# A change to a kernel

A Trainium2 kernel in Tile. Each change is traced through the code before it is run; then its result is given, and at the end why.

## The inputs

From the reference program:

~~~python
kernel_name = 'mk_decoder_preln_d1_seqx_r2_2b562a'
~~~

The reference program's inputs, by name, type and shape:

~~~text
x: float32 [2, 2048, 512]
ctx_1024: float32 [2, 128, 512]
mask_SxS2_bk0: bool [2048, 128]
L0_attn_w_fc: float32 [512, 512]
L0_attn_w_proj: float32 [512, 512]
L0_attn_ln_g: float32 [512]
L0_attn_ln_b: float32 [512]
L0_xattn_Wq: float32 [512, 1024]
L0_xattn_Wk: float32 [512, 1024]
L0_xattn_Wv: float32 [512, 1024]
L0_xattn_Wo: float32 [1024, 512]
L0_ffn_gate_w: float32 [512, 32]
L0_ffn_shared_gate_w: float32 [512, 1024]
L0_ffn_shared_up_w: float32 [512, 1024]
L0_ffn_shared_down_w: float32 [1024, 512]
L0_ffn_routed_gate_w: float32 [32, 512, 1024]
L0_ffn_routed_up_w: float32 [32, 512, 1024]
L0_ffn_routed_down_w: float32 [32, 1024, 512]
~~~

## The kernel

This version passes the check below. Parts that the changes do not touch are left out, as marked.

~~~python
import concourse.bass as bass
import concourse.tile as tile
from concourse import mybir
from contextlib import ExitStack, contextmanager
from itertools import chain, cycle
from concourse.bass import ds
F32 = mybir.dt.float32
FR = mybir.dt.float32r
BF = mybir.dt.bfloat16
I32 = mybir.dt.int32
U32 = mybir.dt.uint32
U8 = mybir.dt.uint8
A = mybir.AluOpType
AF = mybir.ActivationFunctionType
AX = mybir.AxisListType
EN = mybir.EngineType
PSUM = bass.MemoryType.PSUM
DRAM = bass.MemoryType.DRAM
T = 4096
C = 512
E = 32
FI = 1024
EPS = 1e-5
FLT_MAX = 3.4028234663852886e38
CAP = [448, 384] + [256] * 5 + [192] * 4 + [128] * 13 + [64] * 8
BLOCKS = [-(-c // 128) for c in CAP]
BASE = [sum(BLOCKS[:r]) for r in range(E)]
NB = sum(BLOCKS)
NOV = 64
NBLK = NB + NOV
PAIRS = 3
def f32(ap):
    return ap.bitcast(F32)
class Ctx:
    SLOTS = {"A": 8, "B": 8, "C": 6, "D": 6, "E": 4, "F": 8, "G": 4, "H": 3, "I": 2, "J": 2, "K": 2}
    def __init__(self, tc, stack):
        self.tc, self.nc = tc, tc.nc
        enter = stack.enter_context
        self.c = enter(tc.tile_pool(name="c", bufs=1))
        self.sm = enter(tc.tile_pool(name="sm", bufs=3))
        self.raw = enter(tc.tile_pool(name="raw", bufs=6))
        self.W = enter(tc.tile_pool(name="W", bufs=45))
        self.a = enter(tc.tile_pool(name="a", bufs=1))
        self.ps = enter(tc.tile_pool(name="ps", bufs=2, space=PSUM))
    def tile(self, tag, name, dt=F32, shape=(128, 512)):
        return self.a.tile(list(shape), dt, name=name, tag=tag, bufs=self.SLOTS[tag])
    def piece(self, name, shape=(128, 512)):
        return self.W.tile(list(shape), FR, name=name, tag="W")
    def bank(self, tag, name, shape=(128, 512)):
        return self.ps.tile(list(shape), F32, name=name, tag=tag)
    def small(self, name, n=1, dt=F32, bufs=3):
        return self.sm.tile([128, n], dt, name=name, tag=name, bufs=bufs)
    def after(self, *instructions):
        stack = ExitStack()
        for i in instructions:
            stack.enter_context(self.tc.issue_after(i.ins))
        return stack
@contextmanager
def later(g, n):
    g.tc.cur_priority += n
    yield
    g.tc.cur_priority -= n
def split(g, hi, lo, src, lo_engine=None, hi_engine=None):
    if isinstance(lo_engine, cycle):
        lo_engine = next(lo_engine)
    if hi_engine is None:
        g.nc.scalar.copy(hi, src)
    else:
        hi_engine.tensor_copy(hi, src)
    (lo_engine or g.nc.vector).tensor_tensor(lo, src, f32(hi), A.subtract)
def split_steps(g, dram, hi, lo, lo_engine=None):
    for k in range(len(hi)):
        at = 0
        for h, l in zip(hi[k], lo[k]):
            n = h.shape[-1]
            raw = g.raw.tile([128, n], F32, name="raw", tag="raw")
            g.nc.sync.dma_start(raw[:], dram[k * 128:(k + 1) * 128, at:at + n])
            split(g, h, l, raw[:], lo_engine)
            at += n
        if at > 256 or k % 2:
            yield
def weight_steps(g, dram, nk, width, name, lo_engine=None):
    hi, lo = ([[g.piece(name + z)[:] for _ in range(width // 512)] for _ in range(nk)] for z in "hl")
    yield from split_steps(g, dram, hi, lo, lo_engine)
    return hi, lo
def part(w, k, c):
    return w[k][c // 4][:, c % 4 * 128:c % 4 * 128 + 128]
def run(steps):
    try:
        while True:
            next(steps)
    except StopIteration as end:
        return end.value
def rstd(g, var, n, name):
    nc = g.nc
    ve, r0, t, r = (g.small(name + z, n) for z in ("v", "p", "t", "r"))
    nc.vector.tensor_scalar(ve[:], var, EPS, None, A.add)
    g.pow = nc.gpsimd.tensor_tensor(r0[:], ve[:], g.mhalf[:, 0:n], A.pow)
    nc.vector.scalar_tensor_tensor(t[:], r0[:], -0.5, ve[:], A.mult, A.mult)
    nc.vector.tensor_tensor(t[:], t[:], r0[:], A.mult)
    nc.vector.scalar_tensor_tensor(r[:], t[:], 1.5, r0[:], A.add, A.mult)
    return r
def ln_stats(g, xs, name):
    nc = g.nc
    n = len(xs)
    mv = g.sm.tile([128, n, 2], F32, name=name + "m", tag=name + "m")
    for i, x in enumerate(xs):
        s6 = g.small(name + "s", 6)
        nc.vector.bn_stats(s6[:], x)
        nc.vector.bn_aggr(mv[:, i, :], s6[:])
        yield
    return mv, rstd(g, mv[:, :, 1], n, name)
def normalise(g, out, x, mv, rs, i):
    return g.nc.vector.tensor_scalar(out, x, mv[:, i, 0:1], rs[:, i:i + 1], A.subtract, A.mult)
def three(terms):
    (wh, wl), (xh, xl) = terms
    return (wl, xh), (wh, xl), (wh, xh)
def context_steps(g, ctxT, wk, wv, wq, wo, kst, vst):
    nc = g.nc
    pool = nc.gpsimd
# ... lines 121 to 162 left out
def stage0(g, x, wfcT, wpT, lnT, x1, background):
    nc = g.nc
    NT = T // 512
    LAG = 7
    gb = g.c.tile([128, 2, 4], F32, name="gb")
# ... lines 168 to 170 left out
    def prep(t):
        rows = [slice(t * 512 + s * 128, t * 512 + s * 128 + 128) for s in range(4)]
        xt = [g.tile("G", "xt") for _ in rows]
# ... lines 174 to 176 left out
        mv = g.sm.tile([128, 4, 2], F32, name="am", tag="am")
# ... lines 178 to 182 left out
        ve, r0, tt, rs, of = (g.small("a" + z, 8) for z in "vptro")
# ... lines 184 to 195 left out
        for i, v in enumerate(xt):
            y = g.tile("C", "y")
# ... lines 198 to 212 left out
    def prep_head(t, h):
        pt = g.bank("P4", "pt")
        for s in range(4):
            nc.tensor.transpose(pt[:, s * 128:(s + 1) * 128], ys[t][s][:, h * 128:(h + 1) * 128], g.ident)
        g.q = nc.scalar.activation(pt[:], pt[:], AF.Identity, bias=gb[:, 1, h:h + 1], scale=gb[:, 0, h:h + 1])
        qh, ql = g.tile("E", "qh", FR), g.tile("F", "ql", FR)
        split(g, qh[:], ql[:], pt[:])
        qs[t, h] = (qh, ql)
    run(prep(0))
    steps = weight_steps(g, wfcT, 4, 512, "kw", cycle((nc.vector, nc.gpsimd)))
# ... lines 223 to 230 left out
    def av(t, h, kt):
# ... lines 232 to 240 left out
        oT[h] = g.tile("D", "oT")
# ... lines 242 to 244 left out
        for s in range(4):
            rows = x1[t * 512 + s * 128:t * 512 + s * 128 + 128, :]
            b = g.tile("IJ"[s % 2] if t < NT - 1 else "G", "b")
# ... lines 248 to 253 left out
    steps = [(t, h, kt) for t in range(NT) for h in range(4) for kt in range(16)]
    marks = []
    for i, (t, h, kt) in enumerate(steps):
# ... lines 257 to 273 left out
        if i >= LAG:
            av(*steps[i - LAG])
        r = g.tile("K", "rl")
        m0 = nc.scalar.activation(r[:], s[:], AF.Relu)
        apart = i % 8 in (1, 3, 5, 6, 7)
        p = g.tile("H", "p") if apart else s
        m1 = nc.vector.tensor_tensor(p[:], s[:], r[:], A.mult)
        marks = [m0, m1]
        if (t, h, kt) == (NT - 1, 2, 0):
            g.marks = marks
        ph, pl = g.tile("A", "ph", FR), g.tile("B", "pl", FR)
        split(g, ph[:], pl[:], p[:], nc.gpsimd if apart else None, nc.vector if i % 8 == 2 else None)
        P[t, h, kt] = (ph, pl)
    run(background)
    for st in steps[len(steps) - LAG:]:
        av(*st)
def place(t):
    at = t // 4 * 4 + t % 2 * 2 + t % 4 // 2
    return slice(at * 256, at * 256 + 256)
def stage1(g, x1, mask, kst, vst, gate, x2, zT, zF, xs, ef, background):
    nc = g.nc
    NT = T // 256
    yT, Q, PP, PT, V, Z = {}, {}, {}, {}, {}, {}
    def transposed(rows, name, tags="BBEF", banks=("P4", "P4")):
        hi, lo = [], []
        for c in range(2):
            pt = g.bank(banks[c], "tr", (128, 2, 256))
            for k in range(2):
                for s in range(2):
                    nc.tensor.transpose(pt[:, k, s * 128:(s + 1) * 128], rows[s][:, (2 * c + k) * 128:(2 * c + k + 1) * 128], g.ident)
            hi.append(g.tile(tags[c], name + "h", FR, (128, 2, 256)))
            lo.append(g.tile(tags[2 + c], name + "l", FR, (128, 2, 256)))
            split(g, hi[c][:], lo[c][:], pt[:])
        return hi, lo
    def prep(t):
        xt = []
        for s in range(2):
            v = g.raw.tile([128, 512], F32, name="xt", tag="raw")
            nc.sync.dma_start(v[:], x1[t * 256 + s * 128:t * 256 + s * 128 + 128, :])
            xt.append(v)
        mk = g.a.tile([128, 2, 128], U8, name="mk", tag="mk", bufs=2)
# ... lines 315 to 320 left out
        m = g.a.tile([128, 2, 128], F32, name="m", tag="m", bufs=2)
# ... lines 322 to 329 left out
    gw = g.tile("C", "gw", FR, (128, 4, 2 * E))
    graw = g.raw.tile([128, 4, E], F32, name="graw", tag="raw")
    nc.sync.dma_start(graw[:], gate)
    split(g, gw[:, :, 0:E], gw[:, :, E:2 * E], graw[:])
    def load_k(b, q4):
        for p in (2 * q4, 2 * q4 + 1):
            nc.sync.dma_start(f32(kt[p][:]), kst[b, :, p, :, :])
    def load_v(b, q4):
        nc.sync.dma_start(f32(vt[q4][:]), vst[b, :, 2 * q4:2 * q4 + 2, :, :])
# ... lines 339 to 341 left out
    def queries(t, q4):
        hi, lo, m = yT[t]
# ... lines 344 to 351 left out
        qh, ql = g.tile("J", "qh", FR, (128, 2, 256)), g.tile("K", "ql", FR, (128, 2, 256))
        split(g, qh[:], ql[:], o[:])
        Q[t, q4] = (qh, ql)
    def scores(t, q4):
# ... lines 356 to 358 left out
        for s in range(2):
# ... lines 360 to 364 left out
            e = g.tile("A", "e")
# ... lines 366 to 380 left out
    def turn(t, q4):
        e = PP.pop((t, q4))
        PT[t, q4] = []
        for i in range(2):
            pt = g.bank("P4", "pt", (128, 2, 256))
            for h in range(2):
                for s in range(2):
                    hs = slice((2 * i + h) * 128, (2 * i + h + 1) * 128)
                    nc.tensor.transpose(pt[:, h, s * 128:(s + 1) * 128], e[s][:, hs], g.ident)
            p2 = g.tile("HB"[i], "ph", FR, (128, 2, 256)), g.tile("IA"[i], "pl", FR, (128, 2, 256))
            split(g, p2[0][:], p2[1][:], pt[:])
            PT[t, q4].append(p2)
    def values(t, q4, h):
        p2 = PT[t, q4]
        if h == 0:
            V[t, q4] = g.raw.tile([128, 2, 256], F32, name="v", tag="raw")
        v = V[t, q4]
        av = g.bank("P2", "av", (128, 2, 256))
        for i in range(2):
            for n, x_ in enumerate(p2[i][::-1]):
                nc.tensor.matmul(av[:, i, :], vt[q4][:, i, h, :], x_[:, h, :], start=n == 0, stop=n == 1)
        at, other = slice(64 * h, 64 * h + 64), slice(64 - 64 * h, 128 - 64 * h)
        nc.scalar.copy(v[at], av[other])
        nc.vector.tensor_tensor(v[at], av[at], v[at], A.add)
        if h == 0:
            return
        del PT[t, q4]
        vh, vl = g.tile("C", "vh", FR, (128, 2, 256)), g.tile("D", "vl", FR, (128, 2, 256))
        split(g, vh[:], vl[:], v[:], nc.gpsimd)
        V[t, q4] = (vh, vl)
    def outputs(t, q4):
        if q4 == 0:
            Z[t] = [g.bank("P1", "wo") for _ in range(2)]
        v2 = V.pop((t, q4))
        for s in range(2):
            for i in range(2):
                p = 2 * q4 + i
                for n, (w, y) in enumerate(three((wo2, v2))):
                    nc.tensor.matmul(Z[t][s][:], y[:, i, s * 128:(s + 1) * 128], w[p][0], start=p == 0 and n == 0, stop=p == 7 and n == 2)
    def finish(t):
        z = []
        rows = [slice(t * 256 + s * 128, t * 256 + s * 128 + 128) for s in range(2)]
        for s in range(2):
            v = g.tile("G", "xr")
            nc.sync.dma_start(v[:], x1[rows[s], :])
            z.append(v)
        yield
        for s, o in enumerate(Z.pop(t)):
            nc.vector.tensor_tensor(z[s][:], o[:], z[s][:], A.add)
            nc.sync.dma_start(x2[rows[s], :], z[s][:])
        yield
        mv, rs = run(ln_stats(g, [v[:] for v in z], "b"))
        for i, v in enumerate(z):
            normalise(g, v[:], v[:], mv, rs, i)
        yield
        z2 = transposed(z, "z", "BBEF" if t < NT - 2 else "JJKK")
        for i in range(2):
            for c in range(2):
                nc.sync.dma_start(zT[i, :, 2 * c:2 * c + 2, place(t)], f32(z2[i][c][:]))
        with later(g, 40):
            for c in range(2):
                v = g.tile("F", "zf", F32, (128, 2, 256))
                nc.gpsimd.tensor_tensor(v[:], f32(z2[0][c][:]), f32(z2[1][c][:]), A.add)
                nc.sync.dma_start(zF[:, 2 * c:2 * c + 2, place(t)], v[:])
        yield
        lt = g.bank("P4", "lt", (2 * E, 256))
# ... lines 447 to 451 left out
        ls = g.a.tile([2 * E, 256], F32, name="ls", tag="ls", bufs=1)
# ... lines 453 to 457 left out
        l = g.sm.tile([128, 2, E], F32, name="l", tag="l", bufs=2)
        nc.vector.tensor_copy(l[:], lg[:, :, E:2 * E])
        nc.vector.tensor_tensor(l[:], lg[:, :, 0:E], l[:], A.add)
        m8 = g.sm.tile([128, 2, 8], F32, name="m8", tag="m8")
        i8 = g.sm.tile([128, 2, 8], U32, name="i8", tag="i8")
        for s in range(2):
            nc.vector.max(m8[:, s, :], l[:, s, :])
            nc.vector.max_index(i8[:, s, :], m8[:, s, :], l[:, s, :])
        nc.vector.tensor_copy(ef[:, 2 * t:2 * t + 2], i8[:, :, 0])
        sg = g.small("sg", 2)
        nc.scalar.activation(sg[:], m8[:, :, 0], AF.Exp, scale=-1.0)
        nc.vector.tensor_scalar(sg[:], sg[:], 1.0, None, A.add)
        nc.vector.reciprocal(sg[:], sg[:])
        for s in range(2):
            nc.scalar.activation(z[s][:], z[s][:], AF.Copy, scale=sg[:, s:s + 1])
            nc.sync.dma_start(xs[rows[s], :], z[s][:])
    steps = [(t, q4) for t in range(NT) for q4 in range(4)]
    pre, post = {}, {}
    def at(i):
        return steps[i] if 0 <= i < len(steps) else None
    def go(d, k, make):
        if 0 <= k < NT:
            if k not in d:
                d[k] = make(k)
            next(d[k], None)
    for _ in range(2):
        go(pre, 1, prep)
    queries(0, 0)
    for i in range(4 * NT + 12):
        if at(i):
            scores(*at(i))
            if at(i)[0] == NT // 2 - 1:
                load_k(1, i % 4)
        if at(i - 2):
            turn(*at(i - 2))
        if at(i - 3):
            values(*at(i - 3), 0)
        if at(i + 1):
            queries(*at(i + 1))
        if at(i - 5):
            outputs(*at(i - 5))
        if at(i - 3):
            values(*at(i - 3), 1)
            if at(i - 3)[0] == NT // 2 - 1:
                load_v(1, at(i - 3)[1])
        if i % 4 != 1:
            go(pre, (i + 2) // 4 + 1, prep)
        for after in (7, 8, 8, 9, 10, 11):
            if i >= after and (i - after) % 4 == 0:
                go(post, (i - after) // 4, finish)
        for _ in range({4 * NT - 2: 5, 4 * NT - 1: 3, 4 * NT: 2}.get(i, i > 4 * NT)):
            next(background, None)
    run(background)
def bc(ap, axis, n):
    k = ap.shape[-1]
    return ap.unsqueeze(axis).to_broadcast([128, n, k] if axis == 1 else [128, k, n])
def route(g, ef, tab, tri, ids, plan, idx):
    nc = g.nc
    V = nc.vector
    room = []
    def small(name, dt=F32, n=E):
        if not room or room[-1][1] + n > 512:
            room.append([g.W.tile([128, 512], F32, name="small", tag="W"), 0])
        v, at = room[-1]
        room[-1][1] += n
        return v[:, at:at + n].bitcast(dt)
    def big(name, tag="K"):
        return g.tile(tag, "R_" + name, BF, (128, E, E))
    def table(name, a, b, op, c=None, op2=None, tag="K"):
        w = big(name, tag)
        V.tensor_tensor(w[:], a, b, op)
        if c is not None:
            V.tensor_tensor(w[:], w[:], c, op2)
        return w
    def total(out, w):
        V.tensor_reduce(out, w, AX.X, A.add)
    consts = g.a.tile([128, 256], F32, name="consts", tag="m", bufs=2)
# ... lines 535 to 537 left out
    tri32 = g.tile("K", "tri32", F32, (128, 256))
    nc.sync.dma_start(tri32[:], tri)
    trib = g.tile("K", "trib", BF, (128, 256))
# ... lines 541 to 543 left out
    pos, cnt = ([g.W.tile([128, 16, E], F32, name=n, tag="W") for _ in range(2)] for n in ("pos", "cnt"))
# ... lines 545 to 595 left out
    for hf in range(2):
# ... lines 597 to 599 left out
        sel = g.tile("K", "sel", F32, (128, 16, E))
        past = g.tile("K", "past", F32, (128, 16, E))
# ... lines 602 to 614 left out
    pi, hi = small("pi", I32), small("hi", I32)
# ... lines 616 to 633 left out
PRODUCTS = {1: (0, "A11", "B11"), 2: (0, "A12", "B21"), 3: (2, "S4", "B22"), 4: (1, "A22", "T4"),
            5: (2, "S1", "T1"), 6: (1, "S2", "T2"), 7: (1, "S3", "T3")}
TURN = (1, 6, 5, 7, 2, 4, 3)
INPUTS = {"A11": "EEEE", "S2": "FFFF", "S1": "FFFF", "S3": "AAAA", "A12": "AAAA", "A22": "BBBB", "S4": "BBBB"}
def sums(g, zF, G, out):
    nc = g.nc
    for n in "1234":
        out["S" + n] = []
    for j in range(2):
        a = {}
        for half in range(2):
            for c in range(2):
                a[half, c] = v = g.W.tile([128, 512], F32, name="zs", tag="W")
                at = G * 1024 + half * 512
                nc.sync.dma_start(v[:], zF[:, 2 * c + j, at:at + 512])
        yield
        s3, s1, s2, s4 = a[1, 0], a[1, 1], a[0, 0], a[0, 1]
        nc.gpsimd.tensor_tensor(s1[:], s1[:], s3[:], A.add)
        nc.gpsimd.tensor_tensor(s3[:], s2[:], s3[:], A.subtract)
        yield
        nc.gpsimd.tensor_tensor(s2[:], s1[:], s2[:], A.subtract)
        nc.gpsimd.tensor_tensor(s4[:], s4[:], s2[:], A.subtract)
        for n, v in zip("1234", (s1, s2, s3, s4)):
            out["S" + n].append(v)
        yield
def shared_weights(g, sgu, p, w, engines):
    nc = g.nc
    engines = cycle(engines)
    def load(src):
        v = g.raw.tile([128, 512], F32, name="raw", tag="raw")
        nc.sync.dma_start(v[:], src)
        return v
    def put(name, v):
        w[name] = g.piece("swh"), g.piece("swl")
        split(g, w[name][0][:], w[name][1][:], v[:], next(engines))
    def minus(out, x, y):
        nc.gpsimd.tensor_tensor(out[:], x[:], y[:], A.subtract)
    b11 = load(sgu[p, 0])
    put("B11", b11)
    yield
    b12, b22 = load(sgu[p, 1]), load(sgu[p, 3])
    minus(b11, b12, b11)
    t2 = g.raw.tile([128, 512], F32, name="raw", tag="raw")
    minus(t2, b22, b11)
    put("T2", t2)
    yield
    put("T1", b11)
    yield
    minus(b12, b22, b12)
    put("T3", b12)
    yield
    b21 = load(sgu[p, 2])
    put("B21", b21)
    yield
    minus(b21, b21, t2)
    put("T4", b21)
    yield
    put("B22", b22)
    yield
def down_weights(g, wd, p, w):
    for c in range(2):
        raw = g.raw.tile([128, 512], F32, name="raw", tag="raw")
        g.nc.sync.dma_start(raw[:], wd[(2 * p + c) * 128:(2 * p + c + 1) * 128, :])
        w[c] = g.piece("dwh"), g.piece("dwl")
        split(g, w[c][0][:], w[c][1][:], raw[:], (g.nc.gpsimd, g.nc.vector)[c])
        yield
def load_z(g, zT, Z, SUM, G, name):
    tags = iter(INPUTS[name])
    Z[name] = o = []
    for j in range(2):
        o.append([g.tile(next(tags), "z", FR) for _ in range(2)])
        if name[0] == "S":
            split(g, o[j][0][:], o[j][1][:], SUM[name][j][:], g.nc.gpsimd)
            continue
        at = G * 1024 + (int(name[1]) - 1) * 512
        for i in range(2):
            g.nc.sync.dma_start(f32(o[j][i][:]), zT[i, :, (int(name[2]) - 1) * 2 + j, at:at + 512])
def shared_start(g, zT, zF, sgu, first):
    w, Z, SUM = first
    weights, parts = shared_weights(g, sgu, 0, w, (g.nc.gpsimd,)), sums(g, zF, 0, SUM)
    def several(steps, n):
        for _ in range(n):
            next(steps)
            yield
    yield from several(weights, 1)
    load_z(g, zT, Z, SUM, 0, "A11")
    yield from several(parts, 3)
    yield from several(weights, 1)
    yield from several(parts, 3)
    load_z(g, zT, Z, SUM, 0, "S2")
    yield from several(weights, 1)
    load_z(g, zT, Z, SUM, 0, "S1")
    yield
    for n in ("S3", "A12", "A22", "S4"):
        yield from several(weights, 1)
        load_z(g, zT, Z, SUM, 0, n)
def shared(g, zT, zF, x2, out, first, sgu, wd, routing, rest, rest_weights):
    nc = g.nc
    NG = T // 1024
    w, Z, SUM = first
    H, ACC = {}, {}
    def rows(G, half, s):
        at = (4 * G + s // 2 * 2 + half) * 256 + s % 2 * 128
        return slice(at, at + 128)
    def up(G, p, w, between):
        banks = [[g.bank(tag, "gu") for _ in range(2)] for tag in ("P1", "P2", "P3")]
        begun = set()
        P1, U2, U3 = ([None, None] for _ in range(3))
        new = []
        def gate_or_up(x, v, s, half, c):
            if x == 0:
                nc.scalar.activation(s[:], v, AF.Silu)
                return
            nc.vector.tensor_tensor(s[:], v, s[:], A.mult)
            hh, hl = g.tile("C", "hh", FR), g.tile("D", "hl", FR)
            split(g, hh[:], hl[:], s[:])
            H[G, p, half, c] = hh, hl
        for n in TURN:
            at, a, b = PRODUCTS[n]
            for x in range(2):
                o = banks[at][x]
                for j in range(2):
                    wj = [v[:, x * 256 + j * 128:x * 256 + j * 128 + 128] for v in w[b]]
                    for m, (y, z) in enumerate(three((wj, [v[:] for v in Z[a][j]]))):
                        nc.tensor.matmul(o[:], y, z, start=(at, x) not in begun, stop=j == 1 and m == 2, skip_group_check=True)
                        begun.add((at, x))
                if n == 1:
                    P1[x] = g.tile("G", "p1")
                    nc.scalar.copy(P1[x][:], o[:])
                elif n == 6:
                    U2[x] = g.tile("H", "u2")
                    nc.vector.tensor_tensor(U2[x][:], o[:], P1[x][:], A.add)
                elif n == 7:
                    U3[x] = g.tile("I", "u3")
                    nc.vector.tensor_tensor(U3[x][:], o[:], P1[x][:], A.add)
                    nc.vector.tensor_tensor(U3[x][:], banks[2][x][:], U3[x][:], A.add)
                    if x == 0:
                        gate_or_up(0, U3[0][:], U3[0], 1, 1)
                    else:
                        gate_or_up(1, U3[1][:], U3[0], 1, 1)
                elif n == 2:
                    if x == 0:
                        new.append(g.tile("H", "s"))
                    gate_or_up(x, o[:], new[0], 0, 0)
                elif n == 4:
                    nc.vector.tensor_tensor(P1[x][:], o[:], P1[x][:], A.add)
                    gate_or_up(x, P1[x][:], P1[0], 1, 0)
                elif n == 3:
                    nc.vector.tensor_tensor(U2[x][:], o[:], U2[x][:], A.add)
                    gate_or_up(x, U2[x][:], U2[0], 0, 1)
            between(a)
    def down(G, p, w, half, s):
        o = g.bank("P4", "d")
        for c in range(2):
            for n, (v, y) in enumerate(three(([z[:] for z in w[c]], H[G, p, half, c]))):
                nc.tensor.matmul(o[:], y[:, s * 128:(s + 1) * 128], v, start=c == 0 and n == 0, stop=c == 1 and n == 2)
        r = rows(G, half, s)
        if p == 0:
            ACC[half, s] = g.W.tile([128, 512], F32, name="acc", tag="W")
            nc.sync.dma_start(ACC[half, s][:], x2[r, :])
        b = ACC[half, s]
        nc.vector.tensor_tensor(b[:], o[:], b[:], A.add)
        if p == PAIRS - 1:
            nc.sync.dma_start(out[r, :], b[:])
    steps = [(G, p) for G in range(NG) for p in range(PAIRS)]
    before, parts = [], None
    for n, (G, p) in enumerate(steps):
        last = n + 1 == len(steps)
        if p == PAIRS - 2 and G + 1 < NG:
            parts = sums(g, zF, G + 1, SUM)
        wn = {}
        ahead = chain(down_weights(g, wd, p, w), rest_weights if last else shared_weights(g, sgu, steps[n + 1][1], wn, (nc.vector, nc.gpsimd)))
        def between(a):
            for _ in range(2):
                next(ahead, None)
            if parts:
                next(parts, None)
            if p == PAIRS - 1 and G + 1 < NG:
                load_z(g, zT, Z, SUM, G + 1, a)
            if before:
                down(*before.pop(0))
            if n > 0:
                next(routing, None)
        up(G, p, w, between)
        while before:
            down(*before.pop(0))
        for _ in ahead:
            pass
        before = [(G, p, w, half, s) for half in (1, 0) for s in range(4)]
        w = wn
    run(routing)
    rest.load(0)
    while before:
        down(*before.pop(0))
def rest_weights(g, wg, wu, wd):
    g.rest = {}
    for name, w in (("g", wg), ("u", wu)):
        g.rest[name] = o = [[], []]
        for z in range(2):
            t = [g.piece("rw", (128, 2, 256)) for _ in range(2)]
            o[z] += [[t[k // 2][:, k % 2, :]] for k in range(4)]
        yield from split_steps(g, w[:, 256 * PAIRS:], *o)
    g.rest["d"] = yield from weight_steps(g, wd[256 * PAIRS:, :], 2, 512, "rd")
class Rest:
    def __init__(self, g, zT, out):
        self.g, self.zT, self.out = g, zT, out
        self.Z, self.S, self.H = {}, {}, {}
    def load(self, b):
        g, nc = self.g, self.g.nc
        z = []
        for c in range(2):
            z.append([])
            for i in range(2):
                v = g.tile("E", "z", FR, (128, 2, 256))
                nc.sync.dma_start(f32(v[:]), self.zT[i, :, 2 * c:2 * c + 2, place(b)])
                z[c].append(v)
        self.Z[b] = z
    def product(self, b, which, tag):
        g, nc = self.g, self.g.nc
        p = g.bank(tag, which, (128, 2, 256))
        for i in range(2):
            n = 0
            for k in range(4):
                for w, x in three((g.rest[which], self.Z[b][k // 2])):
                    nc.tensor.matmul(p[:, i, :], part(w, k, i), x[:, k % 2, :], start=n == 0, stop=n == 11)
                    n += 1
        return p
    def gate(self, b):
        g, nc = self.g, self.g.nc
        p = self.product(b, "g", "P2")
        s = g.tile("G", "s", F32, (128, 2, 256))
        nc.scalar.activation(s[:], p[:], AF.Silu)
        self.S[b] = s
    def up(self, b):
        g, nc = self.g, self.g.nc
        p = self.product(b, "u", "P3")
        s = self.S.pop(b)
        nc.vector.tensor_tensor(s[:], p[:], s[:], A.mult)
        hh, hl = g.tile("C", "hh", FR, (128, 2, 256)), g.tile("D", "hl", FR, (128, 2, 256))
        split(g, hh[:], hl[:], s[:])
        self.H[b] = hh, hl
        del self.Z[b]
    def down(self, b):
        g, nc = self.g, self.g.nc
        h = self.H.pop(b)
        for j in range(2):
            o = g.bank("P1", "d")
            n = 0
            for k in range(2):
                for w, y in three((g.rest["d"], h)):
                    nc.tensor.matmul(o[:], y[:, k, j * 128:(j + 1) * 128], w[k][0], start=n == 0, stop=n == 5)
                    n += 1
            v = g.tile("I", "v")
            nc.scalar.copy(v[:], o[:])
            nc.gpsimd.dma_start(self.out[b * 256 + j * 128:b * 256 + j * 128 + 128, :], v[:], accum_op=A.add)
def routed(g, xs, rest, plan, idx, wg, wu, wd, out):
# ... lines 890 to 892 left out
    half = [r for r in range(E) if CAP[r] == 64]
# ... lines 894 to 897 left out
        big, one, half = big[1:], [r for r in one if r not in few], half[1:]
    X, S, HT, W = {}, {}, {}, {}
    turns = {"u": cycle("W"), "d": cycle("A" * 8 + "B" * 8), "raw": cycle("rFrFFrFrFFrFrF")}
    def raw_tile():
        tag = next(turns["raw"])
        return g.raw.tile([128, 512], F32, name="raw", tag="raw") if tag == "r" else g.tile(tag, "raw")
    def piece(name, which):
        tag = next(turns["d" if which == "d" else "u"])
        return g.piece(name)[:] if tag == "W" else g.tile(tag, name, FR)[:]
    def load(r, which):
        if r not in W:
            W[r] = {"e": nc.values_load(plan[0:1, r:r + 1], engines=[EN.SP], min_val=0, max_val=E - 1)}
        src, width = {"g": (wg, 1024), "u": (wu, 1024), "d": (wd, 512)}[which]
        m = src[ds(W[r]["e"], 1), :, :].rearrange("o k d -> (o k) d")
        hi, lo = [None] * 8, [None] * 8
        for n in range(8):
            k = n if width == 512 else 2 * n % 8 + n // 4
            hi[k], lo[k] = piece("rh", which), piece("rl", which)
            raw = raw_tile()
            rows, cols = (k, 0) if width == 512 else (k // 2, k % 2)
            nc.sync.dma_start(raw[:], m[rows * 128:(rows + 1) * 128, cols * 512:(cols + 1) * 512])
            split(g, hi[k], lo[k], raw[:])
        W[r][which] = hi, lo
    def gather(b, r, m):
        X[b] = []
        for j in range(-(-m // 128)):
            x = g.tile("H", "x")
            rows = slice(0, min(m, 128))
            nc.gpsimd.indirect_dma_start(out=x[rows], out_offset=None, in_=xs,
                                         in_offset=bass.IndirectOffsetOnAxis(ap=idx[rows, b + j:b + j + 1], axis=0))
            X[b].append(x)
    def turned(x, m, bank, tags):
        for k in range(4):
            nc.tensor.transpose(bank[:, k * m:(k + 1) * m], x[0:m, k * 128:(k + 1) * 128], g.ident[0:m, 0:m])
        hi = g.tile(tags[0], "th", FR, (128, 4, 128))
        if m == 64:
            split(g, hi[:, :, 0:64], hi[:, :, 64:128], bank[:, 0:256].rearrange("p (k n) -> p k n", k=4))
            return (hi,)
        lo = g.tile(tags[1], "tl", FR, (128, 4, 128))
        split(g, hi[:], lo[:], bank[:].rearrange("p (k n) -> p k n", k=4))
        return hi, lo
    def turn(b, r, m, tag="P1"):
# ... lines 940 to 944 left out
        for c in range(2):
# ... lines 946 to 949 left out
            hi, lo = g.tile("J", "th", FR, (128, 2, 256)), g.tile("K", "tl", FR, (128, 2, 256))
            split(g, hi[:], lo[:], pt[:])
            X[b].append((hi, lo))
    def product(p, x, w):
        n, last = 0, len(x) * (1 + len(x[0][0])) - 1
        for (xk, k), wk in zip(x, w):
            terms = three((wk, xk)) if len(xk) == 2 else [(v, xk[0]) for v in wk[::-1]]
            for v, y in terms:
                nc.tensor.matmul(p[:], y[:, k, :], v, start=n == 0, stop=n == last)
                n += 1
    def up_product(b, r, which, tag):
        hi, lo = W[r][which]
        for n in range(2):
            p = g.bank(tag, which)
            product(p, [(X[b], k) for k in range(4)], [(hi[2 * k + n], lo[2 * k + n]) for k in range(4)])
            yield p
    def both(out, p, n=0):
        at, other = slice(64 * n, 64 * n + 64), slice(64 - 64 * n, 128 - 64 * n)
        nc.scalar.copy(out[at], p[other])
        nc.vector.tensor_tensor(out[at], p[at], out[at], A.add)
    def gate(b, r, m):
        S[b] = []
        for n, p in enumerate(up_product(b, r, "g", "P2")):
            if m == 64:
                if n == 0:
                    S[b].append(g.tile("G", "s"))
                both(S[b][0], p, n)
            else:
                s = g.tile("G", "s")
# ... lines 979 to 982 left out
    def up(b, r, m):
        if m == 64:
            u = g.tile("D", "u")
            for n, p in enumerate(up_product(b, r, "u", "P3")):
                both(u, p, n)
            s = S[b][0]
            nc.vector.tensor_tensor(s[:], u[:], s[:], A.mult)
            return
        for s, p in zip(S[b], up_product(b, r, "u", "P3")):
            nc.vector.tensor_tensor(s[:], p[:], s[:], A.mult)
    def hidden(b, r, part):
        if part == 0:
            HT[b] = []
        for q in (2 * part, 2 * part + 1):
# ... lines 997 to 1008 left out
            s = g.tile("G", "s", F32, (128, 2, 256))
            nc.scalar.activation(s[:], o[0][:], AF.Silu)
            nc.vector.tensor_tensor(s[:], o[1][:], s[:], A.mult)
            hh, hl = g.tile("C", "hh", FR, (128, 2, 256)), g.tile("D", "hl", FR, (128, 2, 256))
            split(g, hh[:], hl[:], s[:])
            HT[b].append((hh, hl))
    def turn_h(b, r, m):
        if m == 64:
# ... lines 1017 to 1021 left out
            for n in range(2):
                h = g.tile("C", "th", FR, (128, 4, 128))
# ... lines 1024 to 1027 left out
    def down(b, r, m):
        h = HT.pop(b)
        hi, lo = W[r]["d"]
        for j in range(-(-m // 128)):
            o = g.bank("P1", "d")
            if m < 256:
                product(o, [(h[k // 4], k % 4) for k in range(8)], list(zip(hi, lo)))
            else:
                n = 0
                for k in range(8):
                    for w, y in three(((hi[k], lo[k]), h[k // 2])):
                        nc.tensor.matmul(o[:], y[:, k % 2, j * 128:(j + 1) * 128], w, start=n == 0, stop=n == 23)
                        n += 1
            v = g.tile("I", "v")
            if m == 64:
                both(v, o)
            else:
                nc.scalar.copy(v[:], o[:])
            rows = slice(0, min(m, 128))
            nc.gpsimd.indirect_dma_start(out=out, out_offset=bass.IndirectOffsetOnAxis(ap=idx[rows, b + j:b + j + 1], axis=0),
                                         in_=v[rows], in_offset=None, bounds_check=T - 1, oob_is_err=False, compute_op=A.add)
# ... lines 1049 to 1051 left out
        at = 0
# ... lines 1053 to 1060 left out
    def prepare(b, r, m):
        if r is None:
            if b > 0:
                rest.load(b)
        else:
            gather(b, r, m)
    def first(b, r, m):
        if r is None:
            rest.gate(b)
        elif m < 256:
            gate(b, r, m)
        else:
            hidden(b, r, 0)
    def second(b, r, m):
        if r is None:
            rest.up(b)
        elif m < 256:
            up(b, r, m)
        else:
            hidden(b, r, 1)
    def third(b, r, m):
        if r is None:
            rest.down(b)
        else:
            down(b, r, m)
    def turn_x(b, r, m, *tag):
        if r is not None:
            turn(b, r, m, *tag)
    def turn_hidden(b, r, m):
        if r is not None:
            turn_h(b, r, m)
# ... lines 1092 to 1099 left out
        last = r is not None and (i + 1 == len(blocks) or blocks[i + 1][1] != r)
        if i + 2 < len(blocks):
            prepare(*blocks[i + 2])
        if last and r in nxt:
# ... lines 1104 to 1109 left out
        if last and r in nxt:
# ... lines 1111 to 1119 left out
def overflow(g, xs, plan, ids, wg, wu, wd, out):
    nc, tc = g.nc, g.tc
    with tc.tile_pool(name="a4", bufs=1) as a, tc.tile_pool(name="ps4", bufs=1, space=PSUM) as ps:
        n = nc.values_load(plan[0:1, 96:97], min_val=0, max_val=NOV)
        with tc.For_i(0, n, 1) as i:
            e = nc.values_load(plan[0:1, ds(i + 32, 1)], engines=[EN.SP], min_val=0, max_val=E - 1)
            ix = a.tile([128, 1], I32, name="ix")
            nc.sync.dma_start(ix[:], ids[:, ds(i + NB, 1)])
            w = []
            for src, nk, width in ((wg, 4, 1024), (wu, 4, 1024), (wd, 8, 512)):
                v = a.tile([128, nk, width], F32, name=f"w{len(w)}")
                nc.sync.dma_start(v[:], src[ds(e, 1), :, :].rearrange("o (k p) d -> p (o k) d", p=128))
                w.append(v)
            x = a.tile([128, C], F32, name="x")
            nc.gpsimd.indirect_dma_start(out=x[:], out_offset=None, in_=xs,
                                         in_offset=bass.IndirectOffsetOnAxis(ap=ix[:, 0:1], axis=0))
            pt = ps.tile([128, 512], F32, name="pt")
            for k in range(4):
                nc.tensor.transpose(pt[:, k * 128:(k + 1) * 128], x[:, k * 128:(k + 1) * 128], g.ident)
            xT = a.tile([128, 512], F32, name="xT")
            nc.vector.tensor_copy(xT[:], pt[:])
            h = a.tile([128, 2, 512], F32, name="h")
            for c in range(2):
                o = []
                for j in range(2):
                    p = ps.tile([128, 512], F32, name=f"p{j}{c}")
# ... lines 1146 to 1150 left out
            ht = a.tile([128, 2, 512], F32, name="ht")
            for c in range(2):
                p = ps.tile([128, 512], F32, name=f"q{c}")
# ... lines 1154 to 1156 left out
            p = ps.tile([128, 512], F32, name="dn")
            for k in range(8):
                nc.tensor.matmul(p[:], ht[:, k // 4, (k % 4) * 128:(k % 4 + 1) * 128], w[2][:, k, :], start=k == 0, stop=k == 7)
            v = a.tile([128, 512], F32, name="v")
# ... lines 1161 to 1163 left out
def constants():
    import numpy as np
    tab = np.zeros((128, 160), np.float32)
    tab[:, 0:64] = np.arange(64)
    tab[:, 64:96] = BASE
    tab[:, 96:128] = CAP
    tab[:, 128:160] = np.arange(32)[None, :] * 128 + np.arange(128)[:, None]
    tri = np.ones((128, 256), np.float32)
    tri[:, 0:128] = np.triu(np.ones((128, 128), np.float32), 1)
    return {"tab": tab, "tri": tri, "ident": np.eye(128, dtype=np.float32)}
def build(tc, I, out):
    from contextlib import ExitStack
    nc = tc.nc
    with ExitStack() as outer:
        const = outer.enter_context(tc.tile_pool(name="k", bufs=1))
        d = outer.enter_context(tc.tile_pool(name="dr", bufs=1, space=DRAM))
        ident = const.tile([128, 128], F32, name="ident")
        plan = const.tile([128, 97], I32, name="plan")
        kst = d.tile([2, 128, 8, 2, 256], F32, name="kst")
        vst = d.tile([2, 128, 8, 2, 128], F32, name="vst")
        x1 = d.tile([T, C], F32, name="x1")
        x2 = d.tile([T, C], F32, name="x2")
        zT = d.tile([2, 128, 4, T], F32, name="zT")
        zF = d.tile([128, 4, T], F32, name="zF")
        xs = d.tile([T + 1, C], F32, name="xs")
        ids = d.tile([128, NBLK], I32, name="ids")
        with ExitStack() as inner:
            g = Ctx(tc, inner)
            g.ident = ident[:]
            g.mhalf = g.c.tile([128, 8], F32, name="mhalf")
            nc.gpsimd.memset(g.mhalf[:], -0.5)
            ef = g.c.tile([128, E], F32, name="ef")
            idx = g.c.tile([128, NB], I32, name="idx")
            with later(g, 20):
                nc.sync.dma_start(ident[:], I["ident"])
                empty = g.tile("A", "empty", I32, (128, NBLK))
                nc.gpsimd.memset(empty[:], T)
                nc.sync.dma_start(ids[:], empty[:])
            stage0(g, I["x"], I["wfcT"], I["wpT"], I["lnT"], x1,
                   context_steps(g, I["ctxT"], I["wk"], I["wv"], I["wq"], I["wo"], kst, vst))
            zero = g.c.tile([128, 4], F32, name="zero")
            nc.gpsimd.memset(zero[:], 0.0)
            nc.sync.dma_start(xs[T:T + 1, :].rearrange("o (p k) -> (o p) k", p=128), zero[:])
            first = [{}, {}, {}]
            stage1(g, x1, I["mask"], kst, vst, I["gate"], x2, zT, zF, xs, ef, shared_start(g, zT, zF, I["sgu"], first))
            rest = Rest(g, zT, out)
            shared(g, zT, zF, x2, out, first, I["sgu"], I["sd"],
                   route(g, ef, I["tab"], I["tri"], ids, plan, idx), rest, rest_weights(g, I["sg"], I["su"], I["sd"]))
            routed(g, xs[:], rest, plan, idx, I["rg"], I["ru"], I["rd"], out)
        g.tc = tc
        overflow(g, xs[:], plan, ids, I["rg"], I["ru"], I["rd"], out)
def kernel(x, ctx_1024, mask_SxS2_bk0, L0_attn_w_fc, L0_attn_w_proj, L0_attn_ln_g, L0_attn_ln_b, L0_xattn_Wq, L0_xattn_Wk,
           L0_xattn_Wv, L0_xattn_Wo, L0_ffn_gate_w, L0_ffn_shared_gate_w, L0_ffn_shared_up_w, L0_ffn_shared_down_w,
           L0_ffn_routed_gate_w, L0_ffn_routed_up_w, L0_ffn_routed_down_w):
    import numpy as np
    import concourse.bacc as bacc
    from concourse.bass_utils import run_bass_kernel_spmd
    def arr(a):
        return np.ascontiguousarray(a)
    gu = np.stack([np.asarray(w)[:, :256 * PAIRS].reshape(2, 2, 128, PAIRS, 2, 128)
                   for w in (L0_ffn_shared_gate_w, L0_ffn_shared_up_w)])
    arrays = {
        "x": arr(np.asarray(x).reshape(T, C)),
        "ctxT": arr(np.asarray(ctx_1024).reshape(256, C).T),
        "mask": arr(np.asarray(mask_SxS2_bk0).view(np.uint8).reshape(16, 128, 128).transpose(1, 0, 2)).reshape(128, 2048).view(np.int32),
        "wfcT": arr(np.asarray(L0_attn_w_fc).T),
        "wpT": arr(np.asarray(L0_attn_w_proj).T),
# ... lines 1231 to 1239 left out
    I = {k: nc.dram_tensor(f"in_{k}", a.shape, mybir.dt.from_np(a.dtype), kind="ExternalInput").ap() for k, a in arrays.items()}
    out = nc.dram_tensor("out_0_dram", (T, C), F32, kind="ExternalOutput").ap()
# ... lines 1242 to 1246 left out
~~~

## The check

Each version is built for the chip and then run in the instruction-level simulator with its race detector on. The run must end, and the outputs must be finite and agree with the reference within bounds. A version can fail by a data race, a semaphore race, a deadlock, NaN or inf, wrong values, a read of memory that it has not written, or a refusal by the build. The simulator fills memory that was never written with NaN and refuses most reads of bytes that still belong to an earlier tile. Tile gives a tile its slot at its first write; tiles of one tag take their slots in the order in which the code first writes them, while other ready work may be reordered; a deadlock over slots is found when the kernel is built. The race detector takes semaphore waits and drains, with what follows from them, as order. Queue order serves between TensorE's matmuls and transposes, except in the row-tile case below; on another engine it does not order a compute instruction's write after an earlier compute instruction's read, whatever the distance. It also counts as data races, when nothing orders them, two engines on one PSUM bank and 32-partition quadrant, reads included; two matmuls from different row tiles of one tiling mode into one bank and quadrant; and two Pool instructions in which different Q7 cores both read or both write the same 16 partitions, the cores being counted from each operand's start partition. A wait on an engine's compute instruction covers its earlier compute instructions. Most reads of SBUF or PSUM bytes last written under another tensor's name are refused, padding included.

## Change 1, to the kernel above

~~~diff
--- before.py
+++ after.py
@@ -290,7 +290,7 @@
 def place(t):
     at = t // 4 * 4 + t % 2 * 2 + t % 4 // 2
     return slice(at * 256, at * 256 + 256)
-def stage1(g, x1, mask, kst, vst, gate, x2, zT, zF, xs, ef, background):
+def stage1(g, x1, mask, kst, vst, gate, x2, zT, zF, xs, ef, start):
     nc = g.nc
     NT = T // 256
     yT, Q, PP, PT, V, Z = {}, {}, {}, {}, {}, {}
@@ -472,6 +472,7 @@
             nc.scalar.activation(z[s][:], z[s][:], AF.Copy, scale=sg[:, s:s + 1])
             nc.sync.dma_start(xs[rows[s], :], z[s][:])
     steps = [(t, q4) for t in range(NT) for q4 in range(4)]
+    loads = start.load()
     pre, post = {}, {}
     def at(i):
         return steps[i] if 0 <= i < len(steps) else None
@@ -505,9 +506,11 @@
         for after in (7, 8, 8, 9, 10, 11):
             if i >= after and (i - after) % 4 == 0:
                 go(post, (i - after) // 4, finish)
-        for _ in range({4 * NT - 2: 5, 4 * NT - 1: 3, 4 * NT: 2}.get(i, i > 4 * NT)):
-            next(background, None)
-    run(background)
+        if i >= 32 and i % 2 == 0:
+            start.make()
+        if i >= 4 * NT - 2:
+            next(loads, None)
+    run(loads)
 def bc(ap, axis, n):
     k = ap.shape[-1]
     return ap.unsqueeze(axis).to_broadcast([128, n, k] if axis == 1 else [128, k, n])
@@ -656,16 +659,15 @@
         for n, v in zip("1234", (s1, s2, s3, s4)):
             out["S" + n].append(v)
         yield
-def shared_weights(g, sgu, p, w, engines):
+def shared_weights(g, sgu, p, w):
     nc = g.nc
-    engines = cycle(engines)
     def load(src):
         v = g.raw.tile([128, 512], F32, name="raw", tag="raw")
         nc.sync.dma_start(v[:], src)
         return v
     def put(name, v):
         w[name] = g.piece("swh"), g.piece("swl")
-        split(g, w[name][0][:], w[name][1][:], v[:], next(engines))
+        split(g, w[name][0][:], w[name][1][:], v[:], nc.gpsimd)
     def minus(out, x, y):
         nc.gpsimd.tensor_tensor(out[:], x[:], y[:], A.subtract)
     b11 = load(sgu[p, 0])
@@ -695,43 +697,70 @@
         raw = g.raw.tile([128, 512], F32, name="raw", tag="raw")
         g.nc.sync.dma_start(raw[:], wd[(2 * p + c) * 128:(2 * p + c + 1) * 128, :])
         w[c] = g.piece("dwh"), g.piece("dwl")
-        split(g, w[c][0][:], w[c][1][:], raw[:], (g.nc.gpsimd, g.nc.vector)[c])
-        yield
-def load_z(g, zT, Z, SUM, G, name):
+        split(g, w[c][0][:], w[c][1][:], raw[:])
+        yield
+class Start:
+    WEIGHTS = {"B11": "+0", "T1": "+1-0", "T2": "+3-1+0", "T3": "+3-1", "B21": "+2", "T4": "+2-3+1-0", "B22": "+3"}
+    SUMS = {"S1": "+2+3", "S2": "+2+3-0", "S3": "+0-2", "S4": "+1-2-3+0"}
+    def __init__(self, g, zT, zF, wS, zS, sgu):
+        self.g, self.zT, self.wS, self.zS = g, zT, wS, zS
+        self.w, self.Z = {}, {}
+        self.jobs = [(wS[n], v, [sgu[0, k] for k in range(4)]) for n, v in enumerate(self.WEIGHTS.values())]
+        for j in range(2):
+            src = [zF[:, c + j, half:half + 512] for half in (0, 512) for c in (0, 2)]
+            self.jobs += [(zS[n, j], v, src) for n, v in enumerate(self.SUMS.values())]
+    def make(self):
+        g, nc = self.g, self.g.nc
+        if not self.jobs:
+            return
+        out, signs, src = self.jobs.pop(0)
+        total = None
+        for sign, k in zip(signs[::2], signs[1::2]):
+            v = g.tile("D", "part")
+            nc.sync.dma_start(v[:], src[int(k)])
+            if total is None:
+                total = v
+            else:
+                nc.gpsimd.tensor_tensor(total[:], total[:], v[:], A.add if sign == "+" else A.subtract)
+        hi = g.tile("C", "hi", FR)
+        split(g, hi[:], total[:], total[:], nc.gpsimd)
+        nc.sync.dma_start(out[0], f32(hi[:]))
+        nc.sync.dma_start(out[1], total[:])
+    def load(self):
+        g = self.g
+        for n in TURN:
+            a, b = PRODUCTS[n][1:]
+            at = list(self.WEIGHTS).index(b)
+            self.w[b] = g.piece("swh"), g.piece("swl")
+            for i in range(2):
+                g.nc.sync.dma_start(f32(self.w[b][i][:]), self.wS[at, i])
+            if a[0] == "S":
+                z = z_tiles(g, a)
+                for j in range(2):
+                    for i in range(2):
+                        g.nc.sync.dma_start(f32(z[j][i][:]), self.zS[int(a[1]) - 1, j, i])
+                self.Z[a] = z
+            else:
+                self.Z[a] = load_z(g, self.zT, None, 0, a)
+            yield
+def z_tiles(g, name):
     tags = iter(INPUTS[name])
-    Z[name] = o = []
+    return [[g.tile(next(tags), "z", FR) for _ in range(2)] for _ in range(2)]
+def load_z(g, zT, SUM, G, name):
+    z = z_tiles(g, name)
     for j in range(2):
-        o.append([g.tile(next(tags), "z", FR) for _ in range(2)])
         if name[0] == "S":
-            split(g, o[j][0][:], o[j][1][:], SUM[name][j][:], g.nc.gpsimd)
+            split(g, z[j][0][:], z[j][1][:], SUM[name][j][:], g.nc.gpsimd)
             continue
         at = G * 1024 + (int(name[1]) - 1) * 512
         for i in range(2):
-            g.nc.sync.dma_start(f32(o[j][i][:]), zT[i, :, (int(name[2]) - 1) * 2 + j, at:at + 512])
-def shared_start(g, zT, zF, sgu, first):
-    w, Z, SUM = first
-    weights, parts = shared_weights(g, sgu, 0, w, (g.nc.gpsimd,)), sums(g, zF, 0, SUM)
-    def several(steps, n):
-        for _ in range(n):
-            next(steps)
-            yield
-    yield from several(weights, 1)
-    load_z(g, zT, Z, SUM, 0, "A11")
-    yield from several(parts, 3)
-    yield from several(weights, 1)
-    yield from several(parts, 3)
-    load_z(g, zT, Z, SUM, 0, "S2")
-    yield from several(weights, 1)
-    load_z(g, zT, Z, SUM, 0, "S1")
-    yield
-    for n in ("S3", "A12", "A22", "S4"):
-        yield from several(weights, 1)
-        load_z(g, zT, Z, SUM, 0, n)
-def shared(g, zT, zF, x2, out, first, sgu, wd, routing, rest, rest_weights):
+            g.nc.sync.dma_start(f32(z[j][i][:]), zT[i, :, (int(name[2]) - 1) * 2 + j, at:at + 512])
+    return z
+def shared(g, zT, zF, x2, out, start, sgu, wd, routing, rest, rest_weights):
     nc = g.nc
     NG = T // 1024
-    w, Z, SUM = first
-    H, ACC = {}, {}
+    w, Z = start.w, start.Z
+    H, ACC, SUM = {}, {}, {}
     def rows(G, half, s):
         at = (4 * G + s // 2 * 2 + half) * 256 + s % 2 * 128
         return slice(at, at + 128)
@@ -744,9 +773,9 @@
             if x == 0:
                 nc.scalar.activation(s[:], v, AF.Silu)
                 return
-            nc.vector.tensor_tensor(s[:], v, s[:], A.mult)
+            nc.vector.tensor_tensor(v, v, s[:], A.mult)
             hh, hl = g.tile("C", "hh", FR), g.tile("D", "hl", FR)
-            split(g, hh[:], hl[:], s[:])
+            split(g, hh[:], hl[:], v)
             H[G, p, half, c] = hh, hl
         for n in TURN:
             at, a, b = PRODUCTS[n]
@@ -776,11 +805,11 @@
                         new.append(g.tile("H", "s"))
                     gate_or_up(x, o[:], new[0], 0, 0)
                 elif n == 4:
-                    nc.vector.tensor_tensor(P1[x][:], o[:], P1[x][:], A.add)
-                    gate_or_up(x, P1[x][:], P1[0], 1, 0)
+                    nc.vector.tensor_tensor(o[:], o[:], P1[x][:], A.add)
+                    gate_or_up(x, o[:], P1[0], 1, 0)
                 elif n == 3:
-                    nc.vector.tensor_tensor(U2[x][:], o[:], U2[x][:], A.add)
-                    gate_or_up(x, U2[x][:], U2[0], 0, 1)
+                    nc.vector.tensor_tensor(o[:], o[:], U2[x][:], A.add)
+                    gate_or_up(x, o[:], U2[0], 0, 1)
             between(a)
     def down(G, p, w, half, s):
         o = g.bank("P4", "d")
@@ -802,14 +831,14 @@
         if p == PAIRS - 2 and G + 1 < NG:
             parts = sums(g, zF, G + 1, SUM)
         wn = {}
-        ahead = chain(down_weights(g, wd, p, w), rest_weights if last else shared_weights(g, sgu, steps[n + 1][1], wn, (nc.vector, nc.gpsimd)))
+        ahead = chain(down_weights(g, wd, p, w), rest_weights if last else shared_weights(g, sgu, steps[n + 1][1], wn))
         def between(a):
             for _ in range(2):
                 next(ahead, None)
             if parts:
                 next(parts, None)
             if p == PAIRS - 1 and G + 1 < NG:
-                load_z(g, zT, Z, SUM, G + 1, a)
+                Z[a] = load_z(g, zT, SUM, G + 1, a)
             if before:
                 down(*before.pop(0))
             if n > 0:
@@ -1185,6 +1214,8 @@
         x2 = d.tile([T, C], F32, name="x2")
         zT = d.tile([2, 128, 4, T], F32, name="zT")
         zF = d.tile([128, 4, T], F32, name="zF")
+        wS = d.tile([7, 2, 128, 512], F32, name="wS")
+        zS = d.tile([4, 2, 2, 128, 512], F32, name="zS")
         xs = d.tile([T + 1, C], F32, name="xs")
         ids = d.tile([128, NBLK], I32, name="ids")
         with ExitStack() as inner:
@@ -1204,10 +1235,10 @@
             zero = g.c.tile([128, 4], F32, name="zero")
             nc.gpsimd.memset(zero[:], 0.0)
             nc.sync.dma_start(xs[T:T + 1, :].rearrange("o (p k) -> (o p) k", p=128), zero[:])
-            first = [{}, {}, {}]
-            stage1(g, x1, I["mask"], kst, vst, I["gate"], x2, zT, zF, xs, ef, shared_start(g, zT, zF, I["sgu"], first))
+            start = Start(g, zT, zF, wS, zS, I["sgu"])
+            stage1(g, x1, I["mask"], kst, vst, I["gate"], x2, zT, zF, xs, ef, start)
             rest = Rest(g, zT, out)
-            shared(g, zT, zF, x2, out, first, I["sgu"], I["sd"],
+            shared(g, zT, zF, x2, out, start, I["sgu"], I["sd"],
                    route(g, ef, I["tab"], I["tri"], ids, plan, idx), rest, rest_weights(g, I["sg"], I["su"], I["sd"]))
             routed(g, xs[:], rest, plan, idx, I["rg"], I["ru"], I["rd"], out)
         g.tc = tc
~~~

### Trace

1. The hunks in order.
- `stage1` takes `start`, a `Start` object, in place of `background`. It calls `start.make()` on even i from 32 and `next(loads)` from i = 62.
- `shared_weights` fixes its lo engine to gpsimd; `down_weights` uses the default vector.
- `Start` is new. Its `make` uses tags D (6 slots) and C (6), and writes DRAM `wS`, `zS`. Its `load` fills W pieces and tags E, F, A, B.
- `load_z` returns its tiles, made by `z_tiles`.
- `gate_or_up` and the n = 4 and n = 3 branches write into PSUM banks instead of SBUF.
- The call sites and the two DRAM tiles follow.

2. Do the sign strings give the old operands? Before, b11 became b12-b11 (T1), t2 = b22-T1, T3 = b22-b12, T4 = b21-t2. The strings give T1 `+1-0`, T2 `+3-1+0`, T3 `+3-1`, T4 `+2-3+1-0`, all equal. For the sums, src order is (half 0, c 0), (0, c 2), (512, c 0), (512, c 2), and c + j equals the old 2c + j. Before: s1 = a[1,1]+a[1,0] = 3+2; s3 = 0-2; s2 = s1-0 = 2+3-0; s4 = 1-s2 = 1-2-3+0. `SUMS` matches. Every string begins with +, so taking the first tile as `total` unsigned is right.

3. Are all jobs finished before `load`? There are 7 + 2·4 = 15 jobs. Trips i = 32, 34, ..., 60 make exactly 15; `loads` starts at i = 4·16-2 = 62. Trip 32 makes B11, trip 44 B22, trip 46 S1 of j = 0, trip 60 S4 of j = 1. `wS[7,2]` and `zS[4,2,2]` are therefore written whole before the first read in code, and Tile orders the read after the write. `load` indexes `wS` by position in `WEIGHTS` and `zS` by `int(a[1]) - 1`, as the writers did.

4. Is zF columns 0..1023 written before trip 46? `place(0..3)` gives starts 0, 512, 256, 768. finish(3) reaches its zF part with after = 9, at i = 12+9 = 21. The rows are written long before. `zF` is sliced in `__init__`, before its first write; the slices are symbolic, as with `g.ident = ident[:]`, which is also taken before the DMA that fills it.

5. Is `make` legal and ordered? `split(g, hi[:], total[:], total[:], nc.gpsimd)` has ScalarE copy total to hi, then GpSimd subtract hi in place. The subtract reads hi, so it follows the copy that read total. All operands are SBUF at partition 0, so each Q7 core keeps its own partitions. The DMAs are F32 to F32 on sync, with no cast.

6. lo is now stored as F32 without the FR write, then loaded into an FR piece through `f32(...)`. Could matmul see something different? The value is the residual of an FR rounding, itself short, and any rounding of it is far below the result's precision. The DMA form, F32 view into an FR tile, is that of `load_k`, so the operand's dtype and writer type are of a kind already built.

7. Slots of D and C in `make`. At the end of trip i, vl of steps i-3 and i-4 are live (outputs(i-5) came earlier in the trip): 2. The largest job takes total plus three parts: 2+4 = 6 of 6, and parts are freed as each add ends. Even with fewer slots, total and one part suffice. C holds gw, two vh and one hi: 4 of 6. Lines of `scores`, `queries` and `prep` are left out, so another D or C user cannot be excluded; no printed line shows one.

8. Does the moved load order trap a slot? i = 62: B11, A11 (E). 63: T2, S2 (F). 64: T1, S1 (F). 65: T3, S3 (A). 66: B21, A12 (A). 67: T4, A22 (B). 68: B22, S4 (B). The last A and B user is turn at i-2 = 63, i.e. i = 65, and it precedes `next(loads)` in that trip. The last prep with E and F is t = 15, at i up to 56.

9. F is the sharp point. S2 and S1 hold all 8 slots from i = 64, and finish(14) wants zf in F at i = 56+9 = 65, finish(15) at 69. zf(14) then waits for the n = 6 matmuls of up(0, 0). Moreover finish(15) puts its z2 in J and K, two slots each, held by z2 of finish(14) until zf(14) has read them. Is there a cycle? up(0, 0) up to n = 6 needs P1 banks, freed by the adds of finish(15) before its transposes; P2 banks, last held by `values`; G for p1, freed when finish(14) stores xs, which does not need zf; H; and W pieces B11 and T2, whose slots come from weights used up by i = 68. None waits for zf or for z2 of finish(15). The four S2 slots then serve both zf pairs. The removed generator ran 5, 3, 2 steps at i = 62, 63, 64 and reached load S1 on its tenth step, also at i = 64, so the order at 65 is the same. No cycle.

10. W: 14 pieces as before, and the eight `zs` tiles of the first sums are gone, so pressure falls. Raw use falls as well. DRAM grows by about 5.8 MB.

11. PSUM writes. `TURN` is 1, 6, 5, 7, 2, 4, 3. Bank set 0 takes n = 1, 2; set 1 takes 6, 7, 4; set 2 takes 5, 3. Vector overwrites o only at n = 2, 4 and 3, each the last product of its set, so no matmul accumulates onto changed data. `banks[2][x]` is read at n = 7, before n = 3 overwrites it. The next up takes new tiles and opens with start.

12. Operand rules: `tensor_tensor(v, v, s[:])` has one PSUM input and a 4-byte output. The Trainium skill's page on PSUM allows VectorE one PSUM tensor input and 4-byte writes. The subtract in split reads v (PSUM) and hh (SBUF): also one. At n = 7, v is U3[1] in SBUF, and the in-place form holds too.

13. Values: n = 4, x = 0: o = o+P1[0], silu(o) goes to P1[0]; x = 1: o = o+P1[1], times P1[0]. P1[1] is not overwritten first. n = 3 is alike with U2. At n = 2, new[0] is silu and o is multiplied by it. These equal the old products.

14. Could ScalarE and VectorE meet in one bank? Scalar copy reads v after the vector product; the subtract needs hh from that copy. Silu reads o after the vector add. Each pair has a data dependence, and Tile orders same-bank accesses within a tile besides.

15. Interfaces: `w, Z = start.w, start.Z` comes after `run(loads)`; `SUM` is now a local dict filled by `sums` before `load_z` for G+1; `load_z(g, self.zT, None, 0, a)` runs only for A names. Z[a] keeps its [j][i] layout.

16. No fault was found. The riskiest access is the F-slot chain at i = 64 to 69, closed by the independence of up(0, 0) through n = 6 from zf; next is the in-place PSUM product, closed by the order in `TURN`. What remains is hidden D or C use in stage1. The forecast is that it passes.

Verdict before the run: it passes the check (chance of passing: 83 in 100).

### Result

The version deadlocked.

~~~text
DeadlockException: Deadlock detected!
Tile z_20172 (needed by I-20176, InstDMACopy from kernel.py::757) is waiting for a slot of tag 'E' of pool 'a' (bufs=4); all of that tag's slots are held by z_19103, z_19104, z_19105, z_19106.
Tile zf_19399 (needed by I-19400, InstTensorTensor from kernel.py::443) is waiting for a slot of tag 'F' of pool 'a' (bufs=8); all of that tag's slots are held by z_19235, z_19236, z_19237, z_19238, z_19318, z_19319, z_19320, z_19321.
Tile z_20414 (needed by I-20418, InstDMACopy from kernel.py::757) is waiting for a slot of tag 'B' of pool 'a' (bufs=8); all of that tag's slots are held by z_19512, z_19513, z_19514, z_19515, z_19558, z_19559, z_19560, z_19561.
Tile zh_19571 (needed by I-19573, InstTensorCopy from kernel.py::67) is waiting for a slot of tag 'J' of pool 'a' (bufs=2); all of that tag's slots are held by zh_19382, zh_19391.
Tile raw_20166 (needed by I-20167, InstDMACopy from kernel.py::698) is waiting for a slot of tag 'raw' (without tag= or offset=, a tile's tag is its name) of pool 'raw' (bufs=6); all of that tag's slots are held by raw_19886, raw_19892, raw_19894, raw_19897, raw_19984, raw_20160.
Tile z_20327 (needed by I-20331, InstTensorCopy from kernel.py::67) is waiting for a slot of tag 'A' of pool 'a' (bufs=8); all of that tag's slots are held by z_19409, z_19410, z_19411, z_19412, z_19463, z_19464, z_19465, z_19466.
Tile hh_20031 (needed by I-20033, InstTensorCopy from kernel.py::67) is waiting for a slot of tag 'C' of pool 'a' (bufs=6); all of that tag's slots are held by gw_9341, hh_19734, hh_19764, hh_19788, hh_19808, hh_19980.
Tile gu_20139 (needed by I-20152, InstMatmult from kernel.py::787) is waiting for a slot of tag 'P1' of pool 'ps' (bufs=2); all of that tag's slots are held by gu_19813, gu_20138.
Tile gu_20141 (needed by I-20202, InstMatmult from kernel.py::787) is waiting for a slot of tag 'P2' of pool 'ps' (bufs=2); all of that tag's slots are held by gu_19815, gu_20140.
[cut]
~~~

## Trying a fix

zf_19399 of finish(14) waits behind S2 (z_19235 to 19238) and S1 (z_19318 to 19321), which fill F; Z serves p = 0, 1 and 2. It keeps zh_19382 and zh_19391 in J, so zh_19571 of finish(15) waits. Its "tr" banks then hold P4 against down(0, 0), and gw_9341 with four hh of up(0, 0) and hh_19980 fills C. hh_20031 waits. The set-off is the product into `v` and `o`: gu_19813 and gu_19815 now stay until that split, so up(0, 2) never ends n = 6 and frees S2. Formerly SBUF products freed them. The message is cut. A repair can give zf a slot not tied to up(0, 2). D does that and keeps the PSUM products; finish has the only zf.

~~~diff
--- before.py
+++ after.py
@@ -440,5 +440,5 @@
         with later(g, 40):
             for c in range(2):
-                v = g.tile("F", "zf", F32, (128, 2, 256))
+                v = g.tile("D", "zf", F32, (128, 2, 256))
                 nc.gpsimd.tensor_tensor(v[:], f32(z2[0][c][:]), f32(z2[1][c][:]), A.add)
                 nc.sync.dma_start(zF[:, 2 * c:2 * c + 2, place(t)], v[:])
~~~

Printed lines hold two vl in D when zf is written; make's parts and earlier zf end without later code. Each zf therefore finds a slot, finish(15) gets J and K, and P4 and gw come free before up(0, 1) needs them. C and D then peak at six of six. D has the same tile size, so no space is added. The risks are a left-out D user in stage1 and a fault in the staged weights that the deadlock hid. Chance of passing: 84 in 100.

The patched version passed the check.

The run confirms that moving zf to D breaks the ring while the PSUM products and the staged loads stay. One point of the text before it is too short: gu_19813 waits for the split of n = 2, whose tile is hh_20031, while gu_19815 waits for the split of n = 4, whose C tile comes behind hh_20031. The run does not prove the P4 link, which is inferred from the code, nor show the peaks of C and D; the patched version was not run on a chip. The patch cures the fault. It gives up zf's room in F: zf now shares D's six slots with vl and the parts, so it may wait on them. The longer bank hold stays.

## Why change 1 failed

A slot returns only after its tile's last access, and tiles of one tag are first written in code order (the check's rules). Before the change zf queued behind S2 and S1 as well. The products of n = 2, 4 and 3 lay in `s`, `P1` and `U2` in SBUF, so the banks came free without a C slot, and up(0, 2) could finish its reads of F.

On a chip. The build stops while the instructions are being ordered, so no program exists and nothing reaches a chip.

The trace in hindsight. Step 9 went wrong. It found the F, J and K links of the chain, then wrote "The four S2 slots then serve both zf pairs" after n = 6 of up(0, 0). `Z[a]` is replaced only under `if p == PAIRS - 1 and G + 1 < NG`, so `up` reads S2 and S1 for three pairs; the release comes in up(0, 2). "None waits for zf" therefore tested the wrong stretch and left out up(0, 1), whose C slots depend on `down`.

Step 9 also closed on the S1 load at i = 64 being unchanged. That count is right, but the order of F was never the difference.

Steps 11 to 14 checked the in-place products for values, operands and bank conflicts, and never asked how long a bank stays held. Counting gw + 4 + 1 = 6 in C would have shown that the next split, and so its bank, waits for `down` or for the last read of gw in finish(15). Step 16 repeats the false closing. Step 10's "about 5.8 MB" is also wrong, without bearing on the result: `wS` and `zS` are 14 + 16 blocks of 128 x 512 F32, about 7.9 MB.

To carry over. When a change keeps a result in its PSUM bank until a later split, count the slots that split must wait for. Then follow each waiting tile to the last reader of the slots' holders, over every pass of the loop that reuses them.
